# A change to a kernel

A Trainium2 kernel in Tile for eight cores. Each change is traced through the code before it is run; then its result is given, and at the end why.

## The inputs

From the reference program:

~~~python
kernel_name = 'mk_vit_tower_cls_d1_tok_img1024_r4_0a2d14'
~~~

The reference program's inputs, by name, type and shape, before any split over the cores:

~~~text
x: bfloat16 [64, 3, 96, 96]
cls_tok: bfloat16 [1, 1, 256]
L0_tok_W: bfloat16 [256, 768]
L0_tok_b: bfloat16 [256]
L0_attn_W_key: bfloat16 [256, 256]
L0_attn_W_query: bfloat16 [256, 256]
L0_attn_W_value: bfloat16 [256, 256]
L0_attn_W_proj: bfloat16 [256, 256]
L0_ffn_weight: bfloat16 [256, 256]
L0_ffn_bias: bfloat16 [256]
~~~

## The kernel

This version passes the check below.

~~~python
import contextlib
import ml_dtypes
import numpy as np
from concourse import bass_isa
import concourse.tile as tile
from concourse import mybir
from concourse import replica_groups as rg
F32 = mybir.dt.float32
BF16 = mybir.dt.bfloat16
OP = mybir.AluOpType
ACT = mybir.ActivationFunctionType
AX = mybir.AxisListType
REDMAX = bass_isa.ReduceOp.max
GROUPS = [list(range(8))]
T = 37
NT = 8 * T
H = NT // 2
U = 99
def input_shard_spec():
    return {"x": (("core_a", "core_b", "hbm"), None, None, None)}
def _consts():
    import jax.numpy as jnp
    d = 128
    w = jnp.power(10000.0 * jnp.ones(d, dtype=jnp.float32), 2.0 * jnp.arange(d, dtype=jnp.float32) / d)
    pos = np.asarray(jnp.stack([jnp.sin(w), jnp.cos(w)], axis=1).reshape(-1), dtype=np.float32)
    pos = np.concatenate([pos - pos.mean(), pos.mean(keepdims=True)])
    hi = pos.astype(ml_dtypes.bfloat16)
    lo = (pos - hi.astype(np.float32)).astype(ml_dtypes.bfloat16)
    cls = (np.arange(NT) % T) == 0
    ind = np.stack([~cls / 256.0, cls / 256.0, ~cls * 1.0, ~cls * 1.0]).astype(ml_dtypes.bfloat16)
    return np.stack([hi, lo]), ind
def _peer(arm):
    me = arm.logical
    root = rg.logical_to_physical_core_id(me - me % 8, arm.node_id_4)
    peer = rg.CoreAddress.from_physical(root)
    mask = rg.get_dma_mask_from_physical(arm.pa.phys, root)
    return peer.pnc, peer.rid, mask
def kernel(tc: tile.TileContext, ins: dict, outs: list) -> None:
    nc = tc.nc
    cpos, cind = _consts()
    cdram = (nc.inline_tensor(cpos, name="kpos"), nc.inline_tensor(cind, name="kind"))
    with tc.sbuf_pool(name="sb", bufs=1) as sb, tc.psum_pool(name="ps", bufs=1) as pool:
        n = [0]
        def ps(shape, dt, name, bank):
            n[0] += 1
            return pool.tile(shape, dt, name=f"{name}_{n[0]}", tag=f"{name}_{n[0]}", offset=2048 * bank)
        every = sb.tile([128, 32], F32, name="every")
        G = sb.tile([U, 7, 3, 256], BF16, name="G")
        every2 = sb.tile([128, 24], F32, name="every2")
        G2 = sb.tile([U, 8, 768], BF16, name="G2")
        with tc.manual_schedule(), contextlib.ExitStack() as stack:
            def collective():
                return stack.enter_context(tc.collective(replica_groups=GROUPS, shared_outs=[every[:], G[:], every2[:], G2[:]], sems=6))
            _main(tc, nc, ins, outs[0], cdram, sb, ps, every, G, every2, G2, collective)
def _main(tc, nc, ins, out, cdram, sb, ps, every, G, every2, G2, collective):
    v, s, g, pe, sy = nc.vector, nc.scalar, nc.gpsimd, nc.tensor, nc.sync
    x = ins["x"]
    W = sb.tile([128, 2, 768], BF16, name="W")
    xs = sb.tile([96, 3, 768], BF16, name="xs")
    def load_x(eng, c):
        eng.dma_start(out=xs[:, c, :], in_=x[:, c, :, :].rearrange("n h w -> n (h w)").rearrange("n (k f) -> n k f", f=768))
    def wtile(name):
        return sb.tile([128, 2, 256], BF16, name="t_" + name)
    wn = {}
    def load_w(eng, name):
        t = sb.tile([128, 2, 256], BF16, name="n_" + name)
        eng.dma_start(out=t[:], in_=ins[name][:, :].rearrange("(h p) c -> p h c", p=128))
        wn[name] = t
    s.preload_act_table_set("natural_log_exp_and_others")
    sy.dma_start(out=W[:], in_=ins["L0_tok_W"][:, :].rearrange("(h p) d -> p h d", p=128))
    load_x(s, 0)
    load_x(sy, 1)
    load_x(s, 2)
    wkT, wqT, wvT = wtile("wk"), wtile("wq"), wtile("wv")
    def load_t(eng, t, name):
        eng.dma_start_transpose(out=t[:], in_=ins[name][:, :])
    load_w(sy, "L0_ffn_weight")
    load_t(sy, wkT, "L0_attn_W_key")
    load_w(sy, "L0_attn_W_proj")
    load_t(sy, wqT, "L0_attn_W_query")
    load_t(sy, wvT, "L0_attn_W_value")
    ind = sb.tile([4, NT], BF16, name="ind")
    crow = sb.tile([4, 257], BF16, name="crow")
    s.dma_start(out=crow[2:4], in_=cdram[0][:, :])
    s.dma_start(out=ind[:], in_=cdram[1][:, :])
    warm = sb.tile([128, 512], BF16, name="warm")
    v.memset(warm[:], 0.0)
    identf = sb.tile([128, 128], F32, name="identf")
    v.memset(identf[:], 0.0)
    rb = sb.tile([2, 256], BF16, name="rb")
    mb = sb.tile([2, 256], BF16, name="mb")
    v.memset(mb[:], 1.0)
    g.dma_start(out=rb[0:1], in_=ins["L0_tok_b"][:].rearrange("(o c) -> o c", o=1))
    g.dma_start(out=rb[1:2], in_=ins["cls_tok"][0, :, :])
    g.affine_select(out=identf[:], in_=identf[:], pattern=[[1, 128]], compare_op=OP.not_equal, fill=1.0, base=0, channel_multiplier=-1)
    g.dma_start(out=mb[1:2], in_=ins["L0_ffn_bias"][:].rearrange("(o c) -> o c", o=1))
    pwarm = ps([128, 512], F32, "pwarm", 7)
    for _ in range(7):
        pe.matmul(pwarm[:], warm[:, 0:128], warm[:], start=True, stop=True)
    cmat = sb.tile([128, 2, 256], BF16, name="cmat")
    v.memset(cmat[:], -1.0 / 256.0)
    ones = sb.tile([128, 128], BF16, name="ones")
    v.memset(ones[:], 1.0 / 256.0)
    ident = sb.tile([128, 128], BF16, name="ident")
    v.tensor_copy(out=ident[:], in_=identf[:])
    for kt in range(2):
        v.tensor_scalar(out=cmat[:, kt, kt * 128 : kt * 128 + 128], in0=identf[:], scalar1=-1.0 / 256.0, scalar2=None, op0=OP.add)
    par = sb.tile([128, 2], F32, name="par")
    for r in range(2):
        v.tensor_reduce(out=par[:, r : r + 1], in_=identf[:].rearrange("p (h r d) -> p r h d", r=2, d=16)[:, r], axis=AX.XY, op=OP.add)
    epsc = sb.tile([128, 1], F32, name="epsc")
    sel = sb.tile([128, 2, 64], BF16, name="sel")
    mrow = sb.tile([128, 8, T], BF16, name="mrow")
    onesblk = sb.tile([128, 32], BF16, name="onesblk")
    vblk = sb.tile([128, 8, 8, 32], BF16, name="vblk")
    dT = sb.tile([128, 2, 300], BF16, name="dT")
    sq = sb.tile([128, 2, NT], BF16, name="sq")
    xn = [sb.tile([128, 2, H + 27], BF16, name=f"xn{i}") for i in range(2)]
    km = [sb.tile([128, 2, 4, 2, 64], BF16, name=f"km{i}") for i in range(2)]
    qT = [sb.tile([128, 2, H], BF16, name=f"qT{i}") for i in range(2)]
    OT = sb.tile([128, 300, 2], BF16, name="OT")
    mean = sb.tile([2, 300], BF16, name="mean")
    xq = sb.tile([128, 3, 2, 100], BF16, name="xq")
    am = sb.tile([128, 4], F32, name="am")
    span = sb.tile([128, 6], F32, name="span")
    wa0 = sb.tile([128, 1], F32, name="wa0")
    wa = sb.tile([128, 4], F32, name="wa")
    g.memset(epsc[:], 1e-5)
    g.memset(mrow[:], 0.0)
    g.affine_select(out=mrow[:], in_=mrow[:], pattern=[[0, 8], [1, T]], compare_op=OP.is_ge, fill=-1e30, base=0, channel_multiplier=-1)
    def pool_rest():
        for r in range(2):
            g.tensor_copy(out=sel[:, r, :], in_=identf[:, 0:64])
        for i in range(2):
            g.memset(xn[i][:, :, H:], 0.0)
            g.memset(km[i][:].rearrange("p h n r k -> p (h n r) k")[:, :, T:64], 0.0)
        g.memset(dT[:, :, NT:], 0.0)
        g.memset(OT[:, NT:], 0.0)
        g.memset(mean[:], 1.0)
        g.memset(am[:], 1.0)
        g.memset(span[:], 0.0)
        g.memset(onesblk[:], 0.0)
        g.memset(onesblk[0:64, 0:16], 2.0**-8)
        g.memset(onesblk[64:128, 16:32], 2.0**-8)
        g.partition_all_reduce(wa[:, 0:1], wa0[:], channels=128, reduce_op=REDMAX)
        g.memset(vblk[:], 0.0)
    xr = sb.tile([96, 3, 6, 128], BF16, name="xr")
    xT = sb.tile([128, 3, 6, 96], BF16, name="xT")
    wT = sb.tile([128, 6, 256], BF16, name="wT")
    Wv = W[:].rearrange("p h (a k c) -> p h c a k", a=2, c=3)
    def copy(eng, dst, src):
        eng.copy(out=dst, in_=src) if eng is s else eng.tensor_copy(out=dst, in_=src)
    def reorder(c):
        v.tensor_copy(
            out=xr[:, c].rearrange("p w (h q) -> p w h q", h=8),
            in_=xs[:, c, :].rearrange("p (h w q) -> p w h q", h=8, w=6),
        )
    def xprep(c, eng):
        px = ps([128, 6, 96], BF16, "px", 4 + c)
        for w in range(6):
            pe.transpose(out=px[:, w, :], in_=xr[:, c, w], identity=ident[0:96, 0:96])
        copy(eng, xT[:, c], px[:])
    wpm = sb.tile([128, 8], BF16, name="wpm")
    nm = sb.tile([128, 6], F32, name="nm")
    def wmeans():
        p = ps([128, 6], F32, "pcw", 0)
        for q in range(6):
            for kt in range(2):
                pe.matmul(p[:, q : q + 1], Wv[:, kt, q // 2, q % 2, :], ones[:, 0:1], start=(kt == 0), stop=(kt == 1))
        return p
    pws = {}
    def wprep(c):
        pw = ps([128, 2, 256], BF16, "pw", 1 + c)
        for a in range(2):
            for kt in range(2):
                pe.transpose(out=pw[:, a, kt * 128 : kt * 128 + 128], in_=Wv[:, kt, c, a, :], identity=ident[:])
        pws[c] = pw
    def wcopy(q, eng):
        if eng is s:
            s.activation(out=wT[:, q, :], in_=pws[q // 2][:, q % 2], func=ACT.Identity, bias=nm[:, q : q + 1])
        else:
            v.tensor_scalar(out=wT[:, q, :], in0=pws[q // 2][:, q % 2], scalar1=nm[:, q : q + 1], scalar2=None, op0=OP.add)
    def tpose(t, name, bank):
        p = ps([128, 2, 256], BF16, "p_" + name, bank)
        for kt in range(2):
            for hf in range(2):
                pe.transpose(out=p[:, kt, hf * 128 : hf * 128 + 128], in_=t[:, hf, kt * 128 : kt * 128 + 128], identity=ident[:])
        return p
    wpc = wtile("wpc")
    wn_f = wn["L0_ffn_weight"]
    msum = sb.tile([2, 1], F32, name="msum")
    def patch(c, dst, lhs, nh):
        for a in range(2):
            q = 2 * c + a
            rhs = xT[:, c].rearrange("p w (nh a) -> p a nh w", a=2)[:, a, nh]
            for d, l in zip(dst, lhs(q)):
                pe.matmul(d, l, rhs, start=False, stop=(q == 5), skip_group_check=True)
    def inner(p):
        return p.rearrange("p (n t) -> p n t", t=T)[:, :, 1:T]
    pcw = wmeans()
    reorder(0)
    wprep(0)
    v.tensor_scalar(out=nm[:], in0=pcw[:], scalar1=-1.0, scalar2=None, op0=OP.mult)
    v.tensor_copy(out=wpm[:, 2:8], in_=pcw[:])
    wcopy(0, s)
    wcopy(1, s)
    reorder(1)
    reorder(2)
    v.tensor_reduce(out=msum[:], in_=rb[:], axis=AX.X, op=OP.add)
    xprep(0, v)
    v.tensor_scalar(out=crow[0:2, 0:256], in0=rb[:], scalar1=256.0, scalar2=msum[:], op0=OP.mult, op1=OP.subtract)
    v.tensor_copy(out=crow[0:2, 256:257], in_=msum[:])
    wprep(1)
    wcopy(2, s)
    wcopy(3, s)
    xprep(1, v)
    wprep(2)
    wcopy(4, s)
    wcopy(5, s)
    xprep(2, v)
    v.tensor_reduce(out=wa0[:], in_=wn_f[:], axis=AX.XY, op=OP.max, apply_absolute_value=True)
    pool_rest()
    cc = collective()
    wp = wn["L0_attn_W_proj"]
    cut = (slice(0, H), slice(H, NT))
    rs = sb.tile([128, NT], F32, name="rs")
    pd = [ps([128, 2, 256], F32, "pd", i) for i in range(2)]
    def patch_d(c, i):
        dst = [inner(pd[i][:, hf, 0:H]) for hf in range(2)]
        patch(c, dst, lambda q: [wT[:, q, hf * 128 : hf * 128 + 128] for hf in range(2)], slice(24 * i, 24 * i + 24))
    def rows(dst, lhs, c, first):
        pe.matmul(dst, lhs, ind[:, c], start=first, stop=False, skip_group_check=True)
    def rows_d(i):
        for hf in range(2):
            rows(pd[i][:, hf, 0:H], crow[:, hf * 128 : hf * 128 + 128], cut[i], hf == 0)
    pvar = {}
    def square1(i):
        if i == 0:
            s.activation(out=sq[:, :, cut[i]], in_=pd[i][:, :, 0:H], func=ACT.Square)
        else:
            v.tensor_tensor(out=sq[:, :, cut[i]], in0=dT[:, :, cut[i]], in1=dT[:, :, cut[i]], op=OP.mult)
    def variance(i, bank):
        pvar[i] = ps([128, 512], F32, "pvar", bank)
        for kt in range(2):
            pe.matmul(pvar[i][:, 0:H], ones[:], sq[:, kt, cut[i]], start=(kt == 0), stop=(kt == 1))
    def rstd(i):
        s.activation(out=rs[:, cut[i]], in_=pvar[i][:, 0:H], func=ACT.Ln, bias=epsc[:])
        s.activation(out=rs[:, cut[i]], in_=rs[:, cut[i]], func=ACT.Exp, scale=-0.5)
    def rowsave(i, eng):
        copy(eng, dT[:, :, cut[i]], pd[i][:, :, 0:H])
    def normal(i):
        c = cut[i]
        v.tensor_tensor(out=xn[i][:, :, 0:H], in0=dT[:, :, c], in1=rs[:, c].rearrange("p (o c) -> p o c", o=1).to_broadcast([128, 2, H]), op=OP.mult)
    def qk(w, i, name, bank):
        p = ps([128, 2, H], F32, name, bank)
        for hf in range(2):
            for kt in range(2):
                pe.matmul(p[:, hf, :], w[:, kt, hf * 128 : hf * 128 + 128], xn[i][:, kt, 0:H], start=(kt == 0), stop=(kt == 1))
        return p
    def kevac(p, i, r, eng):
        src = p[:].rearrange("p h (n t) -> p h n t", t=T)
        dst = km[i][:, :, :, r, 0:T]
        m = par[:, r : r + 1]
        if eng is s:
            s.activation(out=dst, in_=src, func=ACT.Copy, scale=m)
        else:
            v.tensor_scalar(out=dst, in0=src, scalar1=m, scalar2=None, op0=OP.mult)
    def qevac(p, i):
        v.tensor_copy(out=qT[i][:], in_=p[:])
    pv = {}
    def vmat(i, b0, b1):
        for r, b in enumerate((b0, b1)):
            pv[i, r] = ps([128, 4, 128], F32, "pv", b)
        for n in range(4):
            for kt in range(2):
                for r in range(2):
                    pe.matmul(pv[i, r][64 * r : 64 * r + 64, n, :], xn[i][:, kt, n * T : n * T + 64], wvT[:, kt].rearrange("p (h r d) -> p r h d", r=2, d=16)[:, r], start=(kt == 0), stop=(kt == 1))
    def vevac(i, r, eng):
        rows = slice(64 * r, 64 * r + 64)
        dst = vblk[rows, 4 * i : 4 * i + 4, :, 16 * r : 16 * r + 16].rearrange("p n h d -> p (n h) d")
        copy(eng, dst, pv[i, r][rows].rearrange("p n (h d) -> p (n h) d", d=16))
    E = [[sb.tile([128, 4, 2, 2, T], BF16, name=f"E{i}{b}") for b in range(2)] for i in range(2)]
    rec = sb.tile([128, 2, 4, 2, T], F32, name="rec")
    pS, pD, pO = {}, {}, {}
    def masks(i, b, bank):
        pS[i, b] = ps([128, 2, 512], F32, "pS", bank)
        for j in range(2):
            pe.matmul(pS[i, b][:, j, 0:NT], sel[:].rearrange("p a k -> p (a k)"), mrow[:].rearrange("p a q -> p (a q)"), start=True, stop=False, skip_group_check=True)
    def scores(i, b):
        for n in range(4):
            for hf in range(2):
                for j in range(2):
                    r = slice(32 * (2 * b + j), 32 * (2 * b + j) + 32)
                    pe.matmul(
                        pS[i, b][:, j, (n * 2 + hf) * T : (n * 2 + hf) * T + T],
                        km[i][r, hf, n].rearrange("p r k -> p (r k)"), qT[i][r, hf, n * T : n * T + T],
                        start=False, stop=True, skip_group_check=True,
                    )
    def exps(i, b):
        s.activation(
            out=E[i][b][:].rearrange("p n j h q -> p j n (h q)"),
            in_=pS[i, b][:, :, 0:NT].rearrange("p j (n c) -> p j n c", n=4), func=ACT.Exp, scale=1.0 / 1024.0,
        )
    def denominators(i):
        for j in range(4):
            pe.matmul(pD[i][32 * j : 32 * j + 32, 0:NT], onesblk[:], E[i][j // 2][:, :, j % 2].rearrange("p n h q -> p n (h q)"), start=True, stop=True)
    def values(i):
        for n in range(4):
            for hf in range(2):
                for j in range(4):
                    pe.matmul(
                        pO[i][32 * j : 32 * j + 32, (n * 2 + hf) * T : (n * 2 + hf) * T + T],
                        vblk[:, 4 * i + n, 4 * hf + j, :], E[i][j // 2][:, n, j % 2, hf, :], start=True, stop=True,
                    )
    def rlog(i):
        s.activation(out=rec[:, i].rearrange("p n h q -> p (n h q)"), in_=pD[i][:, 0:NT], func=ACT.Ln)
    def rexp(i):
        r = rec[:, i].rearrange("p n h q -> p (n h q)")
        s.activation(out=r, in_=r, func=ACT.Exp, scale=-1.0, accum_out=span[:, 3 + i : 4 + i])
    def normalise(i):
        v.tensor_tensor(
            out=OT[:, i * H : i * H + H, :].rearrange("p (n q) h -> p n h q", q=T),
            in0=pO[i][:, 0:NT].rearrange("p (n h q) -> p n h q", n=4, h=2), in1=rec[:, i], op=OP.mult,
        )
    R4, GRID = 1.0 + 2.0**-20, 1.5 * 2**14
    wq8 = sb.tile([128, 2, 256], BF16, name="wq8")
    wn8 = sb.tile([128, 2, 256], BF16, name="wn8")
    wb = sb.tile([128, 2, 256], F32, name="wb")
    wr = sb.tile([128, 2, 256], F32, name="wr")
    tok = [slice(u * U, u * U + U) for u in range(3)]
    pd2 = [None] * 3
    def carry(u, bank):
        pd2[u] = ps([U, 512], F32, "pd2", bank)
        for kt in range(2):
            pe.matmul(pd2[u][:, 0:256], dT[:, kt, tok[u]], cmat[:, kt, :], start=(kt == 0), stop=False)
    def project(u):
        for kt in range(2):
            pe.matmul(pd2[u][:, 0:256], OT[:, tok[u], kt], wpc[:, kt, :], start=False, stop=(kt == 1))
    def fill(k, bank):
        p = ps([128, 512], F32, "pidle", bank)
        for _ in range(k):
            pe.matmul(p[:], warm[:, 0:128], warm[:], start=True, stop=True)
    rows_d(0)
    patch_d(0, 0)
    patch_d(1, 0)
    rows_d(1)
    patch_d(0, 1)
    patch_d(2, 0)
    patch_d(1, 1)
    square1(0)
    rowsave(0, s)
    patch_d(2, 1)
    variance(0, 5)
    rowsave(1, v)
    square1(1)
    masks(0, 0, 6)
    pc = ps([128, 2, 256], F32, "pc", 1)
    for kt in range(2):
        for hf in range(2):
            pe.matmul(pc[:, kt, :], wp[:, hf, kt * 128 : kt * 128 + 128], cmat[:, hf, :], start=(hf == 0), stop=(hf == 1))
    variance(1, 4)
    pfb = ps([128, 4], F32, "pfb", 3)
    for kt in range(2):
        for hf in range(2):
            pe.matmul(pfb[:, kt : kt + 1], wp[:, hf, kt * 128 : kt * 128 + 128], ones[:, 0:1], start=(hf == 0), stop=(hf == 1))
    for i in range(2):
        rstd(i)
    normal(0)
    def centred(kt):
        v.tensor_scalar(out=wpc[:, kt], in0=pc[:, kt], scalar1=2.0**-16, scalar2=None, op0=OP.mult)
    v.tensor_scalar(out=wpm[:, 0:2], in0=pfb[:, 0:2], scalar1=2.0**-16, scalar2=None, op0=OP.mult)
    v.tensor_scalar(out=wpc[:], in0=pc[:], scalar1=2.0**-16, scalar2=None, op0=OP.mult)
    normal(1)
    pkA = qk(wkT, 0, "pk", 2)
    pqA = qk(wqT, 0, "pq", 3)
    masks(0, 1, 4)
    kevac(pkA, 0, 0, s)
    kevac(pkA, 0, 1, s)
    qevac(pqA, 0)
    v.tensor_scalar(out=wa[:, 0:1], in0=wa[:, 0:1], scalar1=1.0, scalar2=None, op0=OP.max)
    pkB = [ps([128, H], F32, "pk", b) for b in range(2)]
    for hf in range(2):
        for kt in range(2):
            pe.matmul(pkB[hf][:], wkT[:, kt, hf * 128 : hf * 128 + 128], xn[1][:, kt, 0:H], start=(kt == 0), stop=(kt == 1))
    pqB = qk(wqT, 1, "pq", 3)
    scores(0, 0)
    scores(0, 1)
    for hf, eng in enumerate((s, v)):
        for r in range(2):
            p, dst = pkB[hf][:].rearrange("p (n t) -> p n t", t=T), km[1][:, hf, :, r, 0:T]
            if eng is s:
                s.activation(out=dst, in_=p, func=ACT.Copy, scale=par[:, r : r + 1])
            else:
                v.tensor_scalar(out=dst, in0=p, scalar1=par[:, r : r + 1], scalar2=None, op0=OP.mult)
    exps(0, 0)
    v.reciprocal(out=wa[:, 1:2], in_=wa[:, 0:1])
    qevac(pqB, 1)
    exps(0, 1)
    masks(1, 0, 0)
    scores(1, 0)
    exps(1, 0)
    masks(1, 1, 6)
    scores(1, 1)
    exps(1, 1)
    v.tensor_scalar(out=wb[:], in0=wn_f[:], scalar1=wa[:, 1:2], scalar2=448.0 * 2**20, op0=OP.mult, op1=OP.mult)
    v.tensor_scalar(out=wa[:, 3:4], in0=wa[:, 0:1], scalar1=448.0**-2, scalar2=None, op0=OP.mult)
    v.scalar_tensor_tensor(out=wr[:], in0=wb[:], scalar=R4, in1=wb[:], op0=OP.mult, op1=OP.subtract)
    vmat(0, 2, 3)
    vevac(0, 0, v)
    vevac(0, 1, s)
    pD[0] = ps([128, 512], F32, "pD", 0)
    denominators(0)
    vmat(1, 4, 5)
    vevac(1, 0, v)
    vevac(1, 1, v)
    pD[1] = ps([128, 512], F32, "pD", 1)
    denominators(1)
    rlog(0)
    rlog(1)
    rexp(0)
    rexp(1)
    pO[0] = ps([128, 512], F32, "pO", 6)
    values(0)
    carry(0, 2)
    carry(1, 3)
    carry(2, 0)
    pO[1] = ps([128, 512], F32, "pO", 7)
    values(1)
    normalise(0)
    normalise(1)
    project(0)
    project(1)
    project(2)
    def square(u):
        s.activation(out=junk[:], in_=pd2[u][:, 0:256], func=ACT.Square, accum_out=span[0:U, u : u + 1])
    def peak(u):
        v.tensor_reduce(out=am[0:U, u : u + 1], in_=pd2[u][:, 0:256], axis=AX.X, op=OP.max, apply_absolute_value=True)
    junk = sb.tile([U, 256], BF16, name="junk")
    for u in range(3):
        square(u)
        peak(u)
        if u == 0:
            v.tensor_scalar(out=wn8[:], in0=wr[:], scalar1=GRID, scalar2=GRID, op0=OP.add, op1=OP.subtract)
    v.tensor_reduce(out=span[:, 5:6], in_=span[:, 0:5], axis=AX.X, op=OP.add)
    v.tensor_scalar(out=am[:, 3:4], in0=span[:, 5:6], scalar1=1e26, scalar2=0.5, op0=OP.is_lt, op1=OP.is_lt)
    r2 = sb.tile([U, 3], F32, name="r2")
    s.activation(out=r2[:], in_=span[0:U, 0:3], func=ACT.Ln, scale=1.0 / 256.0, bias=epsc[0:U])
    s.activation(out=r2[:], in_=r2[:], func=ACT.Exp, scale=-0.5)
    v.tensor_tensor(out=am[0:U, 0:3], in0=am[0:U, 0:3], in1=r2[:], op=OP.mult)
    mine = sb.tile([128, 4], F32, name="mine")
    g.partition_all_reduce(mine[:], am[:], channels=128, reduce_op=REDMAX)
    inc = cc.remote_dma_broadcast_einops(every[:], mine[:], remote_sem=cc.sems[0], repeat="R p f -> S p (R f)")
    cc.wait_inc(cc.sems[0], inc, acquire=[every[:]])
    xh = sb.tile([U, 3, 256], BF16, name="xh")
    pxh = [ps([128, 2, 512], BF16, "pxh", b) for b in (1, 4)]
    pm = ps([1, 512], F32, "pm", 5)
    def means(pm):
        rows(pm[:, 0:NT], crow[:, 256:257], slice(0, NT), True)
        for c in range(3):
            patch(c, [inner(pm[:, 0:NT])], lambda q: [wpm[:, 2 + q : 3 + q]], slice(0, 48))
        for kt in range(2):
            pe.matmul(pm[:, 0:NT], wpm[:, kt : kt + 1], OT[:, 0:NT, kt], start=False, stop=(kt == 1), skip_group_check=True)
    def restore(u):
        pe.matmul(pd2[u][:, 0:256], mean[:, tok[u]], mb[:], start=False, stop=True, skip_group_check=True)
    def hat(u):
        s.activation(out=xh[:, u], in_=pd2[u][:, 0:256], func=ACT.Copy, scale=r2[:, u : u + 1])
    def flip(u):
        for hf in range(2):
            pe.transpose(out=pxh[u > 0][:, hf, max(u - 1, 0) * 100 : max(u - 1, 0) * 100 + U], in_=xh[:, u, hf * 128 : hf * 128 + 128], identity=ident[0:U, 0:U])
    pwf = tpose(wn8, "wf", 6)
    means(pm)
    copy(v, wq8[:], pwf[:])
    for u in range(3):
        hat(u)
        flip(u)
    copy(s, mean[0:1, 0:NT], pm[:, 0:NT])
    for u in range(3):
        restore(u)
    fill(3, 7)
    xa = sb.tile([128, 4], F32, name="xa")
    qb = sb.tile([128, 3, 2, 100], F32, name="qb")
    qr = sb.tile([128, 3, 2, 100], F32, name="qr")
    deq = sb.tile([128, 1], F32, name="deq")
    wqs = sb.tile([128, 2, 256], BF16, name="wqs")
    ob = sb.tile([U, 3, 256], BF16, name="ob")
    def scales(src):
        v.tensor_reduce(out=xa[:, 0:1], in_=src, axis=AX.XY, op=OP.max)
        v.reciprocal(out=xa[:, 1:2], in_=xa[:, 0:1])
        v.tensor_tensor(out=deq[:], in0=xa[:, 0:1], in1=wa[:, 3:4], op=OP.mult)
    def blow(u, eng):
        src = pxh[u > 0][:, :, max(u - 1, 0) * 100 : max(u - 1, 0) * 100 + U]
        if eng is s:
            s.activation(out=qb[:, u, :, 0:U], in_=src, func=ACT.Copy, scale=xa[:, 2:3])
        else:
            v.tensor_scalar(out=qb[:, u, :, 0:U], in0=src, scalar1=xa[:, 1:2], scalar2=448.0 * 2**20, op0=OP.mult, op1=OP.mult)
    def grid(u):
        v.scalar_tensor_tensor(out=qr[:, u, :, 0:U], in0=qb[:, u, :, 0:U], scalar=R4, in1=qb[:, u, :, 0:U], op0=OP.mult, op1=OP.subtract)
        v.tensor_scalar(out=xq[:, u, :, 0:U], in0=qr[:, u, :, 0:U], scalar1=GRID, scalar2=GRID, op0=OP.add, op1=OP.subtract)
    def ffn(u):
        for kt in range(2):
            pe.matmul(pd2[u][:, 0:256], xq[:, u, kt, 0:U], wqs[:, kt, :], start=False, stop=(kt == 1), skip_group_check=True)
    def weigh():
        s.activation(out=wqs[:], in_=wq8[:], func=ACT.Copy, scale=deq[:])
    redo = sb.tile([128, 1], mybir.dt.int32, name="redo")
    every4 = every[:].rearrange("p (r f) -> p r f", f=4)
    scales(every4[:, :, 0:3])
    blow(0, v)
    v.tensor_scalar(out=xa[:, 2:3], in0=xa[:, 1:2], scalar1=448.0 * 2**20, scalar2=None, op0=OP.mult)
    weigh()
    blow(1, s)
    blow(2, s)
    for u in range(3):
        grid(u)
        ffn(u)
    v.tensor_reduce(out=redo[:], in_=every4[:, :, 3], axis=AX.X, op=OP.max)
    copy(s, ob[:, 0], pd2[0][:, 0:256])
    copy(v, ob[:, 1], pd2[1][:, 0:256])
    copy(s, ob[:, 2], pd2[2][:, 0:256])
    of = out[:, :, :].rearrange("n t c -> (n t) c")
    og = of.rearrange("(r t) c -> r t c", t=NT)
    for arm in tc.SwitchCoreId(engines=[mybir.EngineType.Pool, mybir.EngineType.SP]):
        r = arm.logical % 8
        if r == 0:
            total = 0
            for k in range(1, 8):
                kp = rg.logical_to_physical_core_id(arm.logical + k, arm.node_id_4)
                total += bin(rg.get_dma_mask_from_physical(kp, arm.pa.phys)).count("1")
            def own(u):
                m = U if u < 2 else U - 1
                sy.dma_start(out=of[u * U : u * U + m, :], in_=ob[0:m, u])
            def others(u):
                m = U if u < 2 else U - 1
                cc.wait_inc(cc.sems[1 + u], total, acquire=[G[:, :, u, :]])
                sy.dma_start(out=og[1:8, u * U : u * U + m, :].rearrange("r p c -> p r c"), in_=G[0:m, :, u, :])
            own(0)
            own(1)
            others(0)
            own(2)
            others(1)
            others(2)
        else:
            pnc, rid, mask = _peer(arm)
            for u in range(3):
                cc.remote_dma(G[:, r - 1, u], ob[:, u], remote_sem=cc.sems[1 + u], pid=pnc, routing_id=rid, dma_engine_mask=mask)
    flag = nc.values_load(redo[0:1, 0:1], skip_runtime_bounds_check_because="the flag is a maximum of zeros and ones")
    with tc.If(flag > 0):
        for n in range(8):
            i, m = n // 4, n % 4
            pz = ps([T, 4, 512], F32, "pz", 0)
            for hf in range(2):
                for j in range(4):
                    c = slice(128 * hf, 128 * hf + 128)
                    r = slice(32 * j, 32 * j + 32)
                    pe.matmul(pz[:, j, c], mrow[:, 0, :], sel[:].rearrange("p a k -> p (a k)"), start=True, stop=False, skip_group_check=True)
                    pe.matmul(pz[:, j, c], qT[i][r, hf, m * T : m * T + T], km[i][r, hf, m].rearrange("p r k -> p (r k)"), start=False, stop=True, skip_group_check=True)
            pz16 = pz[:, :, 0:256].rearrange("p j (g k) -> p j g k", k=64)
            mx = sb.tile([T, 4, 4], F32, name=f"mx{n}")
            sh = sb.tile([T, 4, 4, 64], F32, name=f"sh{n % 2}_{n}", tag=f"sh{n % 2}")
            eq = sb.tile([T, 8, 128], BF16, name=f"eq{n % 2}_{n}", tag=f"eq{n % 2}")
            v.tensor_reduce(out=mx[:], in_=pz16, axis=AX.X, op=OP.max)
            v.tensor_tensor(out=sh[:], in0=pz16, in1=mx[:].rearrange("p j (g o) -> p j g o", o=1).to_broadcast([T, 4, 4, 64]), op=OP.subtract)
            s.activation(out=eq[:].rearrange("p g k -> p (g k)"), in_=sh[:].rearrange("p j g k -> p (j g k)"), func=ACT.Exp, scale=1.0 / 1024.0)
            pt = ps([128, 8, T + 1], BF16, "pt", 4)
            for k in range(8):
                pe.transpose(out=pt[:, k, 0:T], in_=eq[:, k], identity=ident[0:T, 0:T])
            for b in range(2):
                v.tensor_copy(out=E[i][b][:, m], in_=pt[:].rearrange("p (b j h) q -> p b j h q", h=2, b=2)[:, b, :, :, 0:T])
        for i in range(2):
            pD[i] = ps([128, 512], F32, "pD", 3)
            denominators(i)
            rlog(i)
            rexp(i)
            pO[i] = ps([128, 512], F32, "pO", 4)
            values(i)
            normalise(i)
        for u in range(3):
            pd2[u] = ps([U, 512], F32, "pd2", 5 + u)
            for kt in range(2):
                pe.matmul(pd2[u][:, 0:256], dT[:, kt, tok[u]], cmat[:, kt, :], start=(kt == 0), stop=False)
            project(u)
            square(u)
            peak(u)
        s.activation(out=r2[:], in_=span[0:U, 0:3], func=ACT.Ln, scale=1.0 / 256.0, bias=epsc[0:U])
        s.activation(out=r2[:], in_=r2[:], func=ACT.Exp, scale=-0.5)
        v.tensor_tensor(out=am[0:U, 0:3], in0=am[0:U, 0:3], in1=r2[:], op=OP.mult)
        mine2 = sb.tile([128, 3], F32, name="mine2")
        g.partition_all_reduce(mine2[:], am[:, 0:3], channels=128, reduce_op=REDMAX)
        inc = cc.remote_dma_broadcast_einops(every2[:], mine2[:], remote_sem=cc.sems[4], repeat="R p f -> S p (R f)")
        cc.wait_inc(cc.sems[4], inc, acquire=[every2[:]])
        pm = ps([1, 512], F32, "pm", 4)
        means(pm)
        copy(v, mean[0:1, 0:NT], pm[:, 0:NT])
        pxh[:] = [ps([128, 2, 512], BF16, "pxh", b) for b in (0, 1)]
        for u in range(3):
            hat(u)
            flip(u)
            restore(u)
        scales(every2[:].rearrange("p (r f) -> p r f", f=3))
        weigh()
        for u in range(3):
            blow(u, v)
            grid(u)
            ffn(u)
            copy(v, ob[:, u], pd2[u][:, 0:256])
        inc = cc.remote_dma_broadcast_einops(G2[:], ob[:].rearrange("p u c -> p (u c)"), remote_sem=cc.sems[5], repeat="R p f -> S p R f")
        cc.wait_inc(cc.sems[5], inc, acquire=[G2[:]])
        for u in range(3):
            m = U if u < 2 else U - 1
            sy.dma_start(out=og[:, u * U : u * U + m, :].rearrange("r p c -> p r c"), in_=G2[0:m, :, u * 256 : u * 256 + 256])
~~~

## The check

Each version is built for the chip and then run in the instruction-level simulator with its race detector on. The run must end, and the outputs must be finite and agree with the reference within bounds. A version can fail by a data race, a semaphore race, a deadlock, NaN or inf, wrong values, a read of memory that it has not written, or a refusal by the build. The simulator fills memory that was never written with NaN and refuses most reads of bytes that still belong to an earlier tile. Tile gives a tile its slot at its first write; tiles of one tag take their slots in the order in which the code first writes them, while other ready work may be reordered; a deadlock over slots is found when the kernel is built.

## Change 1, to the kernel above

~~~diff
--- before.py
+++ after.py
@@ -317,10 +317,10 @@
     def rexp(i):
         r = rec[:, i].rearrange("p n h q -> p (n h q)")
         s.activation(out=r, in_=r, func=ACT.Exp, scale=-1.0, accum_out=span[:, 3 + i : 4 + i])
-    def normalise(i):
+    def normalise(i, n0, n1):
         v.tensor_tensor(
-            out=OT[:, i * H : i * H + H, :].rearrange("p (n q) h -> p n h q", q=T),
-            in0=pO[i][:, 0:NT].rearrange("p (n h q) -> p n h q", n=4, h=2), in1=rec[:, i], op=OP.mult,
+            out=OT[:, i * H + n0 * T : i * H + n1 * T, :].rearrange("p (n q) h -> p n h q", q=T),
+            in0=pO[i][:, 0:NT].rearrange("p (n h q) -> p n h q", n=4, h=2)[:, n0:n1], in1=rec[:, i, n0:n1], op=OP.mult,
         )
     R4, GRID = 1.0 + 2.0**-20, 1.5 * 2**14
     wq8 = sb.tile([128, 2, 256], BF16, name="wq8")
@@ -340,6 +340,16 @@
         p = ps([128, 512], F32, "pidle", bank)
         for _ in range(k):
             pe.matmul(p[:], warm[:, 0:128], warm[:], start=True, stop=True)
+    pms = []
+    def means_x(bank):
+        pm = ps([1, 512], F32, "pm", bank)
+        pms.append(pm)
+        rows(pm[:, 0:NT], crow[:, 256:257], slice(0, NT), True)
+        for c in range(3):
+            patch(c, [inner(pm[:, 0:NT])], lambda q: [wpm[:, 2 + q : 3 + q]], slice(0, 48))
+    def means_o():
+        for kt in range(2):
+            pe.matmul(pms[0][:, 0:NT], wpm[:, kt : kt + 1], OT[:, 0:NT, kt], start=False, stop=(kt == 1), skip_group_check=True)
     rows_d(0)
     patch_d(0, 0)
     patch_d(1, 0)
@@ -396,6 +406,7 @@
     v.reciprocal(out=wa[:, 1:2], in_=wa[:, 0:1])
     qevac(pqB, 1)
     exps(0, 1)
+    vmat(0, 2, 3)
     masks(1, 0, 0)
     scores(1, 0)
     exps(1, 0)
@@ -404,30 +415,31 @@
     exps(1, 1)
     v.tensor_scalar(out=wb[:], in0=wn_f[:], scalar1=wa[:, 1:2], scalar2=448.0 * 2**20, op0=OP.mult, op1=OP.mult)
     v.tensor_scalar(out=wa[:, 3:4], in0=wa[:, 0:1], scalar1=448.0**-2, scalar2=None, op0=OP.mult)
+    vevac(0, 0, v)
+    vevac(0, 1, v)
     v.scalar_tensor_tensor(out=wr[:], in0=wb[:], scalar=R4, in1=wb[:], op0=OP.mult, op1=OP.subtract)
-    vmat(0, 2, 3)
-    vevac(0, 0, v)
-    vevac(0, 1, s)
+    vmat(1, 4, 5)
+    carry(0, 2)
     pD[0] = ps([128, 512], F32, "pD", 0)
     denominators(0)
-    vmat(1, 4, 5)
-    vevac(1, 0, v)
-    vevac(1, 1, v)
     pD[1] = ps([128, 512], F32, "pD", 1)
     denominators(1)
     rlog(0)
+    rexp(0)
     rlog(1)
-    rexp(0)
     rexp(1)
+    vevac(1, 0, v)
+    vevac(1, 1, v)
     pO[0] = ps([128, 512], F32, "pO", 6)
     values(0)
-    carry(0, 2)
     carry(1, 3)
-    carry(2, 0)
+    carry(2, 4)
     pO[1] = ps([128, 512], F32, "pO", 7)
     values(1)
-    normalise(0)
-    normalise(1)
+    means_x(5)
+    normalise(0, 0, 4)
+    normalise(1, 0, 2)
+    normalise(1, 2, 4)
     project(0)
     project(1)
     project(2)
@@ -452,14 +464,7 @@
     inc = cc.remote_dma_broadcast_einops(every[:], mine[:], remote_sem=cc.sems[0], repeat="R p f -> S p (R f)")
     cc.wait_inc(cc.sems[0], inc, acquire=[every[:]])
     xh = sb.tile([U, 3, 256], BF16, name="xh")
-    pxh = [ps([128, 2, 512], BF16, "pxh", b) for b in (1, 4)]
-    pm = ps([1, 512], F32, "pm", 5)
-    def means(pm):
-        rows(pm[:, 0:NT], crow[:, 256:257], slice(0, NT), True)
-        for c in range(3):
-            patch(c, [inner(pm[:, 0:NT])], lambda q: [wpm[:, 2 + q : 3 + q]], slice(0, 48))
-        for kt in range(2):
-            pe.matmul(pm[:, 0:NT], wpm[:, kt : kt + 1], OT[:, 0:NT, kt], start=False, stop=(kt == 1), skip_group_check=True)
+    pxh = [ps([128, 2, 512], BF16, "pxh", b) for b in (0, 1)]
     def restore(u):
         pe.matmul(pd2[u][:, 0:256], mean[:, tok[u]], mb[:], start=False, stop=True, skip_group_check=True)
     def hat(u):
@@ -468,12 +473,12 @@
         for hf in range(2):
             pe.transpose(out=pxh[u > 0][:, hf, max(u - 1, 0) * 100 : max(u - 1, 0) * 100 + U], in_=xh[:, u, hf * 128 : hf * 128 + 128], identity=ident[0:U, 0:U])
     pwf = tpose(wn8, "wf", 6)
-    means(pm)
+    means_o()
     copy(v, wq8[:], pwf[:])
     for u in range(3):
         hat(u)
         flip(u)
-    copy(s, mean[0:1, 0:NT], pm[:, 0:NT])
+    copy(s, mean[0:1, 0:NT], pms.pop()[:, 0:NT])
     for u in range(3):
         restore(u)
     fill(3, 7)
@@ -572,7 +577,7 @@
             rexp(i)
             pO[i] = ps([128, 512], F32, "pO", 4)
             values(i)
-            normalise(i)
+            normalise(i, 0, 4)
         for u in range(3):
             pd2[u] = ps([U, 512], F32, "pd2", 5 + u)
             for kt in range(2):
@@ -587,9 +592,9 @@
         g.partition_all_reduce(mine2[:], am[:, 0:3], channels=128, reduce_op=REDMAX)
         inc = cc.remote_dma_broadcast_einops(every2[:], mine2[:], remote_sem=cc.sems[4], repeat="R p f -> S p (R f)")
         cc.wait_inc(cc.sems[4], inc, acquire=[every2[:]])
-        pm = ps([1, 512], F32, "pm", 4)
-        means(pm)
-        copy(v, mean[0:1, 0:NT], pm[:, 0:NT])
+        means_x(4)
+        means_o()
+        copy(v, mean[0:1, 0:NT], pms.pop()[:, 0:NT])
         pxh[:] = [ps([128, 2, 512], BF16, "pxh", b) for b in (0, 1)]
         for u in range(3):
             hat(u)
~~~

### Trace

1. The hunks in order:
   - `normalise(i, n0, n1)` slices `OT`, `pO[i]` and `rec` by sequence.
   - `means` is split into `means_x(bank)` and `means_o()`, with the list `pms` holding the tile.
   - `vmat(0, 2, 3)` moves ahead of `masks(1, 0, 0)`; it touches banks 2 and 3.
   - `vevac(0, 0, v)` and `vevac(0, 1, v)` move ahead of the `wr` op, the second now on the Vector engine. `vmat(1, 4, 5)` and `carry(0, 2)` precede the denominators. The log/exp order becomes 0,0,1,1. `vevac(1, *)` follow. `carry(2, 0)` becomes `carry(2, 4)`, `means_x(5)` is added, and normalise is split into three calls.
   - `pxh` moves from banks 1,4 to 0,1; the old `pm` and `means` go.
   - `means_o()` replaces `means(pm)`, and the mean copy uses `pms.pop()`.
   - The redo branch uses `normalise(i, 0, 4)`, `means_x(4)`, `means_o()` and `pms.pop()`.

2. Slices of `normalise`. H = 148 = 4·37. For (0,0,4) the `OT` tokens are 0:148; for (1,0,2) they are 148:222; for (1,2,4) they are 222:296. The output view for a two-sequence call is [128,2,2,37]. `in0` is `pO[1]` as [128,4,2,37] cut to [128,2,2,37], and `rec[:, 1, 0:2]` is [128,2,2,37]. The union is 0:296, and `g.memset(OT[:, NT:], 0.0)` writes 296:300. Only `in0` is in PSUM, so the limit of one PSUM tensor input that the Trainium skill gives under PSUM is kept. Closed.

3. Early `vmat(0, 2, 3)`. Bank 2 held `pkA`, last read by `kevac(pkA, 0, 0, s)` and `kevac(pkA, 0, 1, s)`; bank 3 held `pqB`, last read by `qevac(pqB, 1)`, which stands before the new place. Can the matrix queue stall in a circle here? `qevac(pqB, 1)` needs the `pqB` matmuls and, by vector queue position, the second-half copies of `pkB` and the reciprocal of `wa[:, 1:2]`. The latter descends from `g.partition_all_reduce(wa[:, 0:1], ...)`, whose source `wa0` comes from a loaded weight. None needs a matmul after `pqB`. No circle. The operands `xn[0]` (columns up to 111+64 = 175 = H+27, tail zeroed) and `wvT` are ready.

4. `masks(1, 0, 0)` covers banks 0 and 1, since [128,2,512] F32 is 4096 bytes. Those held `pkB`, read before. `masks(1, 1, 6)` covers 6 and 7, held by `pS[0,0]`, read by `exps(0, 0)`. Neither overlaps the live `pv[0,*]` in 2 and 3. Closed.

5. `vevac(0, 1, v)`: source rows 64:128 of bank 3, destination rows 64:128 of `vblk`, as a vector copy. `copy` selects `eng.tensor_copy` for `v`. `vmat` writes those rows through `pv[i, r][64 * r : 64 * r + 64, ...]`, and nothing reads the unwritten half. The background `g.memset(vblk[:], 0.0)` precedes it in trace order and Tile orders the overlap. The off-diagonal zeros stay. Closed.

6. `vmat(1, 4, 5)`: banks 4 and 5 held `pS[0,1]`, read by `exps(0, 1)`. `xn[1]` was written by `normal(1)` and its tail by the memset. Closed.

7. `carry(0, 2)` now opens bank 2 before the denominators. `pv[0,0]` is last read by `vevac(0, 0, v)`, already issued. The matrix queue waits there on the vector queue: `wb`, `wa[:, 3:4]`, `vevac(0,0)`. These need only `vmat(0)` and earlier. No circle. Will anything clear the accumulation bits of bank 2 before `project(0)`, `restore(0)` and `ffn(0)`? The Trainium skill says under PSUM that a starting matmul clears the whole bank over its quadrants. Later starting matmuls go to banks 0 and 1 (`pD`), 6 and 7 (`pO`), 3 and 4 (`pd2`), 5 (`pm`); the transposes go to 6 (`pwf`) and 0,1 (`pxh`); `fill(3, 7)` uses 7. Bank 2 is untouched until the redo branch, by which time `copy(s, ob[:, 0], pd2[0][:, 0:256])` has read it. Closed.

8. Denominators: `pD[0]` at bank 0 and `pD[1]` at bank 1 take over `pS[1,0]`, last read by `exps(1, 0)`. `denominators(1)` needs `E[1][1]` from `exps(1, 1)`. The scalar queue then runs rlog(0), rexp(0), rlog(1), rexp(1): each `rexp(i)` reads its own `rec[:, i]` and accumulates into its own `span` column 3+i. The swap changes no data.

9. `vevac(1, 0, v)` and `vevac(1, 1, v)` read banks 4 and 5. They now come after `wr` on the vector queue, before `normalise`. `values(0)` uses `vblk` sequences 0..3 and `values(1)` uses 4..7, issued after. `carry(1, 3)` needs `pv[0,1]` released: `vevac(0, 1, v)` is issued. `carry(2, 4)` needs `pv[1,0]` released: `vevac(1, 0, v)` is issued. `pO[0]` at 6 and `pO[1]` at 7 replace `pS[1,1]`, read by `exps(1, 1)`. Closed.

10. `means_x(5)`: bank 5 held `pv[1,1]`, read by `vevac(1, 1, v)`. Sources: `crow[:, 256:257]` (rows 0:2 computed, 2:4 loaded), `ind`, `xT`, and `wpm[:, 2:8]` copied from `pcw`. All precede it. `rows(..., True)` starts columns 0:296 and `patch` adds with `start=False`. Does the long gap to `means_o()` damage the sum? No matmul starts in bank 5 between: the intervening ones are `project` in 2,3,4 and `tpose` in 6. `stop=(q == 5)` is inert, since the skill states that last_mm has no observable effect, and `means_o` passes `start=False` with `skip_group_check=True`. The sum equals the old one.

11. `means_o()` reads `wpm[:, 0:2]`, written from `pfb`, and all of `OT[:, 0:NT]`, covered by step 2. `pms[0]` is the only entry; `copy(s, mean[0:1, 0:NT], pms.pop()[:, 0:NT])` takes it out, so in the redo branch `means_x(4)` makes the new tile `pms[0]` again. No stale tile is addressed.

12. `pxh` at 0 and 1: previous tenants `pD[0]` and `pD[1]`, last read by `rlog(0)` and `rlog(1)`. `pd2[2]` has left bank 0 for 4, so no overlap. Size 2·512·2 = 2048 bytes, one bank each. `flip(0)` writes `pxh[0]`, `flip(1)` and `flip(2)` columns 0 and 100 of `pxh[1]`. An odd transpose count zeroes the following slot: 99 or 199, outside the columns read (0:99 and 100:199). `pwf` at 6 waits on `normalise(0, 0, 4)`; `fill` at 7 on the two halves for sequence group 1. Closed.

13. Redo branch banks: `pz` takes 0..3, held by `pxh`, `pd2[0]`, `pd2[1]`, all read by `blow` and the `ob` copies. `pt` at 4 replaces `pd2[2]`, read by `copy(s, ob[:, 2], ...)`. `pD` at 3, `pO` at 4, then `pd2` at 5,6,7 after `pm`, `pwf` and `pidle` are done. `means_x(4)` follows the last read of `pO[1]` by `normalise(1, 0, 4)`. `pxh` at 0,1 follows `pz`. No old tile is accessed after its bank is taken.

14. Names: no call to `means` or the old `pm` survives; both `normalise` forms carry three arguments. No semaphore or remote transfer line changes. No fault stands. The riskiest access is `carry(2, 4)` together with `means_x(5)` taking the banks of `pv[1,*]`; both are closed by `vevac(1, 0, v)` and `vevac(1, 1, v)` issued before them on a queue that needs nothing from the later matmuls. The forecast is a pass.

Verdict before the run: it passes the check (chance of passing: 90 in 100).

### Result

The version passed the check.

## Why change 1 passed

A near version deadlocked:

~~~text
concourse.bass_interp.DeadlockException: Deadlock detected!
Tile pd2_60_2965 (needed by I-2966, InstMatmult from kernel.py::584) is waiting for a slot of tag 'pd2_60' (without tag= or offset=, a tile's tag is its name) of pool 'ps' (bufs=1); live tiles on the bytes of that tag's free slots: pm_35_588.
If tiles on the same bytes must be live at the same time, give one of them other bytes, for example with offset= or a larger ring window.
Core 0, ins I-2967, InstMatmult from kernel.py::584 deadlocked waiting for instruction I-2966, InstMatmult from kernel.py::584 to start in instruction I-2967
[cut]
~~~

From that version to this one:

~~~diff
--- before.py
+++ after.py
@@ -479,5 +479,5 @@
         hat(u)
         flip(u)
-    copy(s, mean[0:1, 0:NT], pms[0][:, 0:NT])
+    copy(s, mean[0:1, 0:NT], pms.pop()[:, 0:NT])
     for u in range(3):
         restore(u)
@@ -595,5 +595,5 @@
         means_x(4)
         means_o()
-        copy(v, mean[0:1, 0:NT], pms[-1][:, 0:NT])
+        copy(v, mean[0:1, 0:NT], pms.pop()[:, 0:NT])
         pxh[:] = [ps([128, 2, 512], BF16, "pxh", b) for b in (0, 1)]
         for u in range(3):
~~~

The place that could most easily have broken is the lifetime of the first `pm` tile, which the list `pms` can carry past the point where another tile needs its bank. `means_x(5)` puts it in bank 5, and `means_o()` always writes `pms[0]`. In the redo branch `pd2[u] = ps([U, 512], F32, "pd2", 5 + u)` takes bank 5 for u = 0, and `means_x(4)` with `means_o()` comes later.

In the near version `pms[0][:, 0:NT]` left the old tile in the list. The second `means_x(4)` appended behind it, so the second `means_o()` still wrote the bank 5 tile. That made the old tile live until after the new `pd2` carry, which needed the same bytes. The message says so: `pd2_60_2965` waits for a slot, with `pm_35_588` live on its bytes. The old tile, written before the `tc.If` and again inside it, keeps its bytes until the branch ends, hence the deadlock.

`copy(s, mean[0:1, 0:NT], pms.pop()[:, 0:NT])` empties the list, so that copy is the old tile's last access, and `means_o()` later finds the new tile at index 0. The rule is in the message: tiles on the same bytes cannot be live together.

The trace in hindsight. The forecast was right. Step 11 decided it: the pop makes the redo branch's tile `pms[0]`. Step 13 adds the bank side, placing the redo `pd2` at 5, 6, 7 after `pm` is done. Neither names the deadlock that a kept entry would cause. The recounts in steps 2, 3, 4, 12 and 13 hold: 148, 175, 4096 bytes, columns 99 and 199, and the bank lists. Step 14 put the main risk at `carry(2, 4)` and `means_x(5)` over `pv[1,*]`; the near version's run shows a break at the reuse of `pm_35_588`'s bytes instead. The pass settles the slot doubts of steps 3, 7 and 9 for the build and the simulator; a chip run is not run.

To carry over. When a change keeps a PSUM tile in a Python list so that a helper can write it later, check which tile each later call's index picks, and whether that tile's last access comes before another tile takes its bank.
